# A change to a kernel

A Trainium2 kernel in Tile for eight cores. Each change is traced through the code before it is run; then its result is given, and at the end why.

## The inputs

From the reference program:

~~~python
kernel_name = 'mk_flamingo_gated_d1_seqx_r8_b95adf'
~~~

The reference program's inputs, by name, type and shape, before any split over the cores:

~~~text
x: bfloat16 [8, 128, 256]
ctx_2048: bfloat16 [8, 128, 256]
g_xattn: bfloat16 [1]
g_ffn: bfloat16 [1]
L0_xattn_ssm_kernel: bfloat16 [16, 256]
L0_xattn_D: bfloat16 [16]
L0_ffn_w_gate_up: bfloat16 [2048, 256]
L0_ffn_w_proj: bfloat16 [256, 1024]
~~~

## The kernel

This version passes the check below.

~~~python
import concourse.bass as bass
import concourse.tile as tile
from concourse import mybir
AX = ("core_a", "core_b", "hbm")
F32 = mybir.dt.float32
BF = mybir.dt.bfloat16
U16 = mybir.dt.uint16
ALU = mybir.AluOpType
ACTF = mybir.ActivationFunctionType
ENG = mybir.EngineType
GROUPS = [list(range(8))]
def input_shard_spec():
    return {
        "x": (None, AX, None),
        "ctx_2048": (None, AX, None),
        "L0_xattn_ssm_kernel": (AX, None),
        "L0_xattn_D": (AX,),
        "L0_ffn_w_gate_up": (AX, None),
        "L0_ffn_w_proj": (None, AX),
    }
def sub_ap(t, ap):
    return bass.AP(t.tensor, t.offset, [list(t.ap[0])] + [list(a) for a in ap])
def kernel(tc, ins, outs):
    nc = tc.nc
    V, A, PE, G, SP = nc.vector, nc.scalar, nc.tensor, nc.gpsimd, nc.sync
    x, ctx = ins["x"], ins["ctx_2048"]
    ker, dvec = ins["L0_xattn_ssm_kernel"], ins["L0_xattn_D"]
    wgu, wp = ins["L0_ffn_w_gate_up"], ins["L0_ffn_w_proj"]
    out = outs[0]
    with (
        tc.sbuf_pool(name="sb", bufs=1) as sb,
        tc.psum_pool(name="ps", bufs=1) as ps,
        tc.tile_pool(name="dr", bufs=1, space=bass.MemoryType.DRAM) as dr,
        tc.manual_schedule(engines={ENG.DVE, ENG.Activation, ENG.PE, ENG.Pool, ENG.SP}),
    ):
        C = sb.tile([128, 256], BF, name="C")
        X = sb.tile([128, 256], BF, name="X")
        WA = sb.tile([128, 8, 64], BF, name="WA")
        WB = sb.tile([128, 4, 64], BF, name="WB")
        Tl = sb.tile([128, 2, 128], BF, name="Tl")
        Td = sb.tile([128, 2, 128], BF, name="Td")
        gt = sb.tile([128, 2], BF, name="gt")
        dt_ = sb.tile([128, 2], BF, name="dt_")
        zero = sb.tile([2, 128], BF, name="zero")
        ones = sb.tile([128, 256], BF, name="ones")
        half = sb.tile([128, 1], F32, name="half")
        tpad = dr.tile([2, 384], BF, name="tpad")
        E = sb.tile([128, 256], BF, name="E")
        I = sb.tile([128, 128], BF, name="I")
        J = sb.tile([128, 128], BF, name="J")
        Zd = sb.tile([128, 128], BF, name="Zd")
        Zo = sb.tile([128, 128], BF, name="Zo")
        V.memset(zero[:], 0.0)
        V.memset(ones[:], 1.0)
        A.dma_start(out=tpad[:, 128:384], in_=ker[:, :])
        A.preload_act_table_set("silu_and_others")
        SP.dma_start(out=C[:], in_=ctx[:, :, :].rearrange("b c l -> (b c) l"))
        SP.dma_start(
            out=WA[:].rearrange("p (t g) e -> p t (g e)", t=2), in_=wgu[:, :].rearrange("(t p) d -> p t d", t=2)
        )
        A.dma_start(out=X[:], in_=x[:, :, :].rearrange("b c l -> (b c) l"))
        G.dma_start(out=tpad[:, 0:128], in_=zero[:])
        k_ = ker[:, :]
        SP.dma_start(out=Tl[:], in_=bass.AP(k_.tensor, k_.offset + 1, [[1, 128], [256, 2], [1, 128]]))
        A.dma_start(
            out=WB[:].rearrange("p (t g) e -> p t (g e)", t=2), in_=wp[:, :].rearrange("(t p) d -> p t d", t=2)
        )
        tp = tpad[:, :]
        SP.dma_start(out=Td[:], in_=bass.AP(tp.tensor, tp.offset + 1, [[1, 128], [384, 2], [1, 128]]))
        SP.dma_start(out=gt[:, 0:1], in_=ins["g_xattn"][:].unsqueeze(0).partition_broadcast(128))
        SP.dma_start(out=dt_[:], in_=dvec[:].unsqueeze(0).partition_broadcast(128))
        SP.dma_start(out=gt[:, 1:2], in_=ins["g_ffn"][:].unsqueeze(0).partition_broadcast(128))
        V.memset(half[:], -0.5)
        V.memset(Zo[:], -1.0 / 256)
        G.affine_select(
            out=E[:], in_=ones[:], pattern=[[-8, 2], [-16, 8], [0, 2], [-1, 8]],
            compare_op=ALU.is_equal, fill=0.0, base=0, channel_multiplier=1,
        )
        G.affine_select(
            out=I[:], in_=ones[:, 0:128], pattern=[[-1, 128]],
            compare_op=ALU.is_equal, fill=0.0, base=0, channel_multiplier=1,
        )
        G.affine_select(
            out=J[:], in_=ones[:, 0:128], pattern=[[1, 128]],
            compare_op=ALU.is_equal, fill=0.0, base=-127, channel_multiplier=1,
        )
        V.tensor_scalar(Zd[:], I[:], -1.0 / 256, None, ALU.add)
        mineA = sb.tile([128, 512], BF, name="mineA")
        mineB = sb.tile([128, 256], BF, name="mineB")
        everyA = sb.tile([128, 8, 512], BF, name="everyA")
        everyB = sb.tile([128, 8, 256], BF, name="everyB")
        fin = sb.tile([128, 256], BF, name="fin")
        allo = sb.tile([128, 8, 256], BF, name="allo")
        col = tc.collective(replica_groups=GROUPS, shared_outs=[everyA[:], everyB[:], allo[:]], sems=3)
        cc = col.__enter__()
        kps = ps.tile([128, 2, 256], F32, name="kps", tag="k")
        kx = sb.tile([128, 2, 256], BF, name="kx")
        kv = [sb.tile([128, 16, 64], BF, name=f"kv{t}") for t in range(2)]
        Cr = sb.tile([128, 2, 128], BF, name="Cr")
        V.tensor_copy(Cr[:], sub_ap(C[:, 127:], [[128, 2], [-1, 128]]))
        for t in range(2):
            PE.matmul(kps[:, t, :], Cr[:, t, :], E[:], start=True, stop=True)
        A.copy(kx[:, 0, :], kps[:, 0, :])
        A.copy(kx[:, 1, :], kps[:, 1, :])
        def quant_scales(W, n, nm):
            asum = sb.tile([128, n], F32, name="asum" + nm)
            sc = sb.tile([128, n], BF, name="sc" + nm)
            thr = sb.tile([128, n], F32, name="thr" + nm)
            aw = sb.tile([128, n, 64], BF, name="aw" + nm)
            V.tensor_reduce(asum[:], W[:], mybir.AxisListType.X, ALU.add, apply_absolute_value=True)
            V.tensor_scalar(sc[:], asum[:], 1.0 / 64, 1e-8, ALU.mult, ALU.max)
            V.tensor_scalar(thr[:], sc[:], 0.501953125, None, ALU.mult)
            V.tensor_scalar(aw[:].bitcast(U16), W[:].bitcast(U16), 0x7FFF, None, ALU.bitwise_and)
            return sc, thr, aw
        def quant_sign(W, n, nm, sc):
            sg = sb.tile([128, n, 64], BF, name="sg" + nm)
            A.activation(sg[:], W[:], ACTF.Sign)
            G.tensor_tensor(sg[:], sg[:], sub_ap(sc[:], [[1, n], [0, 64]]), ALU.mult)
            return sg
        def quant_fin(n, nm, thr, aw, sg):
            mk = sb.tile([128, n, 64], BF, name="mk" + nm)
            wq = sb.tile([128, n, 64], BF, name="wq" + nm)
            V.tensor_tensor(mk[:], aw[:], sub_ap(thr[:].bitcast(BF)[:, 1:], [[2, n], [0, 64]]), ALU.is_gt)
            V.tensor_tensor(wq[:], mk[:], sg[:], ALU.mult)
            return wq
        scA, thrA, awA = quant_scales(WA, 8, "A")
        sgA = quant_sign(WA, 8, "A", scA)
        def make_kv(t):
            src = kx[:, t, :]
            V.tensor_tensor(
                sub_ap(kv[t][:, :, :], [[64, 16], [8, 8], [1, 8]]),
                sub_ap(src, [[16, 16], [1, 8], [1, 8]]),
                sub_ap(src, [[16, 16], [0, 8], [1, 8]]),
                ALU.mult,
            )
        st = sb.tile([128, 6], F32, name="st")
        mv = sb.tile([128, 2], F32, name="mv")
        rs = sb.tile([128, 1], F32, name="rs")
        nm = sb.tile([128, 1], F32, name="nm")
        Q = sb.tile([128, 256], BF, name="Q")
        Xc = sb.tile([128, 256], BF, name="Xc")
        V.bn_stats(st[:], X[:])
        V.bn_aggr(mv[:], st[:])
        V.tensor_scalar(rs[:], mv[:, 1:2], 1e-5, None, ALU.add)
        G.tensor_tensor(rs[:], rs[:], half[:], ALU.pow)
        make_kv(0)
        V.scalar_tensor_tensor(nm[:], mv[:, 0:1], -1.0, rs[:], ALU.mult, ALU.mult)
        A.activation(Q[:], X[:], ACTF.Identity, bias=nm[:], scale=rs[:])
        qps = ps.tile([128, 2, 256], F32, name="qps", tag="k")
        qx = sb.tile([128, 2, 256], BF, name="qx")
        wqA = quant_fin(8, "A", thrA, awA, sgA)
        wtA = ps.tile([128, 512], BF, name="wtA", tag="w")
        wqf = wqA[:].rearrange("p g e -> p (g e)")
        for t in range(2):
            for k in range(2):
                PE.transpose(
                    wtA[:, k * 256 + t * 128:k * 256 + t * 128 + 128],
                    wqf[:, t * 256 + k * 128:t * 256 + k * 128 + 128], I[:],
                )
        A.copy(mineA[:], wtA[:])
        incA = cc.remote_dma_broadcast_einops(everyA[:], mineA[:], remote_sem=cc.sems[0], repeat="R p f -> S p R f")
        for t in range(2):
            PE.matmul(qps[:, t, :], Q[:, t * 128:(t + 1) * 128], E[:], start=True, stop=True)
        th = sb.tile([128, 2], F32, name="th")
        A.activation(th[:], gt[:], ACTF.Tanh)
        make_kv(1)
        df = sb.tile([128, 2], F32, name="df")
        dj = sb.tile([128, 2, 128], BF, name="dj")
        V.tensor_copy(df[:], dt_[:])
        for h in range(2):
            V.tensor_scalar(dj[:, h, :], J[:], df[:, h:h + 1], None, ALU.mult)
        V.tensor_tensor(Td[:], Td[:], dj[:], ALU.add)
        P = [sb.tile([128, 8, 8, 2, 8], BF, name=f"P{lt}") for lt in range(2)]
        y = [[ps.tile([128, 512], F32, name=f"y{lt}{h}", tag=f"b{lt * 2 + h}") for h in range(2)] for lt in range(2)]
        ys = [sb.tile([128, 512], BF, name=f"ys{lt}") for lt in range(2)]
        def kvh(t, h):
            return kv[t][:, h * 8:(h + 1) * 8, :].rearrange("p b e -> p (b e)")
        for h in range(2):
            PE.matmul(y[1][h][:], Tl[:, h, :], kvh(0, h), start=True, stop=False)
        for h in range(2):
            PE.matmul(y[0][h][:], Td[:, h, :], kvh(0, h), start=True, stop=True)
        for h in range(2):
            PE.matmul(y[1][h][:], Td[:, h, :], kvh(1, h), start=False, stop=True)
        A.activation(qx[:, 0, :], qps[:, 0, :], ACTF.Identity, scale=th[:, 0:1])
        A.activation(qx[:, 1, :], qps[:, 1, :], ACTF.Identity, scale=th[:, 0:1])
        A.activation(Xc[:], X[:], ACTF.Identity, bias=mv[:, 0:1], scale=-1.0)
        xc = [ps.tile([128, 128], F32, name=f"xc{t}", tag=f"xc{t}") for t in range(2)]
        nI = sb.tile([128, 128], BF, name="nI")
        G.tensor_scalar(nI[:], I[:], -1.0, None, ALU.mult)
        for t in range(2):
            PE.matmul(xc[t][:], Xc[:, t * 128:(t + 1) * 128], nI[:], start=True, stop=False)
        for lt in range(2):
            A.copy(ys[lt][:], y[lt][1][:])
            for h in range(2):
                yy = y[lt][0] if h == 0 else ys[lt]
                V.tensor_tensor(
                    P[lt][:, :, :, h, :].rearrange("p s b j -> p b s j"),
                    sub_ap(yy[:], [[64, 8], [8, 8], [1, 8]]),
                    sub_ap(qx[:, lt, h * 128:], [[16, 8], [1, 8], [1, 8]]),
                    ALU.mult,
                )
                for s in range(8):
                    for t in range(2):
                        PE.matmul(
                            sub_ap(xc[t][:, h * 8:], [[16, 8], [1, 8]]),
                            (Zd if t == lt else Zo)[:], P[lt][:, s, :, h, :],
                            start=False, stop=(lt == 1 and h == 1 and s == 7),
                        )
        scB, thrB, awB = quant_scales(WB, 4, "B")
        sgB = quant_sign(WB, 4, "B", scB)
        wqB = quant_fin(4, "B", thrB, awB, sgB)
        wtB = ps.tile([128, 256], BF, name="wtB", tag="w")
        wqf = wqB[:].rearrange("p g e -> p (g e)")
        yT = [sb.tile([128, 128], BF, name=f"yT{t}") for t in range(2)]
        sq = [sb.tile([128, 128], BF, name=f"sq{t}") for t in range(2)]
        V.tensor_copy(yT[0][:], xc[0][:])
        A.copy(yT[1][:], xc[1][:])
        for t in range(2):
            A.activation(sq[t][:], xc[t][:], ACTF.Square, scale=1.0 / 16)
        for t in range(2):
            PE.transpose(wtB[:, t * 128:t * 128 + 128], wqf[:, t * 128:t * 128 + 128], I[:])
        V.tensor_copy(mineB[:], wtB[:])
        incB = cc.remote_dma_broadcast_einops(everyB[:], mineB[:], remote_sem=cc.sems[1], repeat="R p f -> S p R f")
        cc.wait_inc(cc.sems[0], incA, acquire=[everyA[:]])
        cc.wait_inc(cc.sems[1], incB, acquire=[everyB[:]])
        g_, u_ = [], []
        var = ps.tile([128, 1], F32, name="var", tag="w")
        rs2 = sb.tile([128, 1], F32, name="rs2")
        for hf in range(2):
            for up in range(2):
                b_ = ps.tile([128, 512], F32, name=f"gu{hf}{up}", tag=f"b{hf * 2 + up}")
                (u_ if up else g_).append(b_)
                for k in range(2):
                    r = up * 4 + hf * 2
                    PE.matmul(
                        b_[:], yT[k][:], everyA[:, r:r + 2, k * 256:(k + 1) * 256],
                        start=(k == 0), stop=(k == 1),
                    )
                if hf == 0 and up == 0:
                    for t in range(2):
                        PE.matmul(var[:], sq[t][:], ones[:, 0:1], start=(t == 0), stop=(t == 1))
                    V.tensor_scalar(rs2[:], var[:], 1e-5, None, ALU.add)
                    G.tensor_tensor(rs2[:], rs2[:], half[:], ALU.pow)
        xn = ps.tile([128, 256], F32, name="xn", tag="k")
        xs = sb.tile([128, 256], F32, name="xs")
        sil = [sb.tile([128, 512], BF, name=f"sil{i}") for i in range(2)]
        hh = [sb.tile([128, 512], BF, name=f"hh{i}") for i in range(2)]
        hs = sb.tile([128, 512], BF, name="hs")
        ss = sb.tile([128, 2], F32, name="ss")
        hT = [sb.tile([128, 512], BF, name=f"hT{i}") for i in range(2)]
        hTp = [ps.tile([128, 512], BF, name=f"hTp{i}", tag=f"xc{i}") for i in range(2)]
        o = ps.tile([128, 256], F32, name="o", tag="w")
        rr = sb.tile([128, 1], F32, name="rr")
        def natural(lt):
            ncol = slice(lt * 128, (lt + 1) * 128)
            PE.matmul(xn[:, ncol], I[:], X[:, ncol], start=True, stop=False)
            for s in range(8):
                PE.matmul(
                    xn[:, ncol], P[lt][:, s, :, :, :].rearrange("p b h j -> p (b h j)"), I[:],
                    start=False, stop=(s == 7),
                )
        def flip(i):
            for q in range(4):
                PE.transpose(hTp[i][:, q * 128:(q + 1) * 128], hh[i][:, q * 128:(q + 1) * 128], I[:])
        def proj(i):
            for q in range(4):
                PE.matmul(
                    o[:], hT[i][:, q * 128:(q + 1) * 128], everyB[:, i * 4 + q, :],
                    start=(i == 0 and q == 0), stop=(i == 1 and q == 3),
                )
        for i in range(2):
            A.activation(sil[i][:], g_[i][:], ACTF.Silu, scale=rs2[:])
        natural(0)
        natural(1)
        V.scalar_tensor_tensor(hh[0][:], u_[0][:], rs2[:], sil[0][:], ALU.mult, ALU.mult)
        flip(0)
        A.activation(hs[:], hh[0][:], ACTF.Square, accum_out=ss[:, 0:1])
        V.scalar_tensor_tensor(hh[1][:], u_[1][:], rs2[:], sil[1][:], ALU.mult, ALU.mult)
        V.tensor_copy(hT[0][:], hTp[0][:])
        A.copy(xs[:], xn[:])
        flip(1)
        proj(0)
        A.activation(hs[:], hh[1][:], ACTF.Square, accum_out=ss[:, 1:2])
        V.tensor_copy(hT[1][:], hTp[1][:])
        proj(1)
        V.tensor_tensor(rr[:], ss[:, 0:1], ss[:, 1:2], ALU.add)
        V.tensor_scalar(rr[:], rr[:], 1.0 / 1024, 1.1920929e-07, ALU.mult, ALU.add)
        G.tensor_tensor(rr[:], rr[:], half[:], ALU.pow)
        G.tensor_tensor(rr[:], rr[:], th[:, 1:2], ALU.mult)
        V.scalar_tensor_tensor(fin[:], o[:], rr[:], xs[:], ALU.mult, ALU.add)
        inc = cc.remote_dma_broadcast_einops(allo[:], fin[:], remote_sem=cc.sems[2], repeat="R p f -> S p R f")
        cc.wait_inc(cc.sems[2], inc, acquire=[allo[:]])
        col.__exit__(None, None, None)
        for b in range(8):
            eng = SP if b % 2 == 0 else A
            eng.dma_start(
                out=out[b, :, :].rearrange("(r q) l -> q r l", q=16), in_=allo[b * 16:(b + 1) * 16, :, :]
            )
~~~

## The check

Each version is built for the chip and then run in the instruction-level simulator with its race detector on. The run must end, and the outputs must be finite and agree with the reference within bounds. A version can fail by a data race, a semaphore race, a deadlock, NaN or inf, wrong values, a read of memory that it has not written, or a refusal by the build. The simulator fills memory that was never written with NaN and refuses most reads of bytes that still belong to an earlier tile. Tile gives a tile its slot at its first write; tiles of one tag take their slots in the order in which the code first writes them, while other ready work may be reordered; a deadlock over slots is found when the kernel is built.

## Change 1, to the kernel above

~~~diff
--- before.py
+++ after.py
@@ -39,7 +39,8 @@
         WB = sb.tile([128, 4, 64], BF, name="WB")
         Tl = sb.tile([128, 2, 128], BF, name="Tl")
         Td = sb.tile([128, 2, 128], BF, name="Td")
-        gt = sb.tile([128, 2], BF, name="gt")
+        gx = sb.tile([128, 1], BF, name="gx")
+        gf = sb.tile([128, 1], BF, name="gf")
         dt_ = sb.tile([128, 2], BF, name="dt_")
         zero = sb.tile([2, 128], BF, name="zero")
         ones = sb.tile([128, 256], BF, name="ones")
@@ -47,29 +48,30 @@
         tpad = dr.tile([2, 384], BF, name="tpad")
         E = sb.tile([128, 256], BF, name="E")
         I = sb.tile([128, 128], BF, name="I")
-        J = sb.tile([128, 128], BF, name="J")
+        nI = sb.tile([128, 128], BF, name="nI")
+        dj = sb.tile([128, 2, 128], BF, name="dj")
         Zd = sb.tile([128, 128], BF, name="Zd")
         Zo = sb.tile([128, 128], BF, name="Zo")
+        V.memset(ones[:], 1.0)
         V.memset(zero[:], 0.0)
-        V.memset(ones[:], 1.0)
-        A.dma_start(out=tpad[:, 128:384], in_=ker[:, :])
+        SP.dma_start(out=C[:], in_=ctx[:, :, :].rearrange("b c l -> (b c) l"))
+        A.dma_start(
+            out=WA[:].rearrange("p (t g) e -> p t (g e)", t=2), in_=wgu[:, :].rearrange("(t p) d -> p t d", t=2)
+        )
         A.preload_act_table_set("silu_and_others")
-        SP.dma_start(out=C[:], in_=ctx[:, :, :].rearrange("b c l -> (b c) l"))
-        SP.dma_start(
-            out=WA[:].rearrange("p (t g) e -> p t (g e)", t=2), in_=wgu[:, :].rearrange("(t p) d -> p t d", t=2)
-        )
-        A.dma_start(out=X[:], in_=x[:, :, :].rearrange("b c l -> (b c) l"))
+        SP.dma_start(out=X[:], in_=x[:, :, :].rearrange("b c l -> (b c) l"))
+        G.dma_start(out=tpad[:, 128:384], in_=ker[:, :])
         G.dma_start(out=tpad[:, 0:128], in_=zero[:])
         k_ = ker[:, :]
         SP.dma_start(out=Tl[:], in_=bass.AP(k_.tensor, k_.offset + 1, [[1, 128], [256, 2], [1, 128]]))
-        A.dma_start(
-            out=WB[:].rearrange("p (t g) e -> p t (g e)", t=2), in_=wp[:, :].rearrange("(t p) d -> p t d", t=2)
-        )
+        SP.dma_start(out=dt_[:], in_=dvec[:].unsqueeze(0).partition_broadcast(128))
         tp = tpad[:, :]
         SP.dma_start(out=Td[:], in_=bass.AP(tp.tensor, tp.offset + 1, [[1, 128], [384, 2], [1, 128]]))
-        SP.dma_start(out=gt[:, 0:1], in_=ins["g_xattn"][:].unsqueeze(0).partition_broadcast(128))
-        SP.dma_start(out=dt_[:], in_=dvec[:].unsqueeze(0).partition_broadcast(128))
-        SP.dma_start(out=gt[:, 1:2], in_=ins["g_ffn"][:].unsqueeze(0).partition_broadcast(128))
+        SP.dma_start(out=gx[:], in_=ins["g_xattn"][:].unsqueeze(0).partition_broadcast(128))
+        SP.dma_start(
+            out=WB[:].rearrange("p (t g) e -> p t (g e)", t=2), in_=wp[:, :].rearrange("(t p) d -> p t d", t=2)
+        )
+        SP.dma_start(out=gf[:], in_=ins["g_ffn"][:].unsqueeze(0).partition_broadcast(128))
         V.memset(half[:], -0.5)
         V.memset(Zo[:], -1.0 / 256)
         G.affine_select(
@@ -80,11 +82,8 @@
             out=I[:], in_=ones[:, 0:128], pattern=[[-1, 128]],
             compare_op=ALU.is_equal, fill=0.0, base=0, channel_multiplier=1,
         )
-        G.affine_select(
-            out=J[:], in_=ones[:, 0:128], pattern=[[1, 128]],
-            compare_op=ALU.is_equal, fill=0.0, base=-127, channel_multiplier=1,
-        )
         V.tensor_scalar(Zd[:], I[:], -1.0 / 256, None, ALU.add)
+        V.tensor_scalar(nI[:], I[:], -1.0, None, ALU.mult)
         mineA = sb.tile([128, 512], BF, name="mineA")
         mineB = sb.tile([128, 256], BF, name="mineB")
         everyA = sb.tile([128, 8, 512], BF, name="everyA")
@@ -93,104 +92,123 @@
         allo = sb.tile([128, 8, 256], BF, name="allo")
         col = tc.collective(replica_groups=GROUPS, shared_outs=[everyA[:], everyB[:], allo[:]], sems=3)
         cc = col.__enter__()
-        kps = ps.tile([128, 2, 256], F32, name="kps", tag="k")
-        kx = sb.tile([128, 2, 256], BF, name="kx")
+        G.affine_select(
+            out=dj[:], in_=sub_ap(dt_[:], [[1, 2], [0, 128]]), pattern=[[0, 2], [1, 128]],
+            compare_op=ALU.is_equal, fill=0.0, base=-127, channel_multiplier=1,
+        )
+        warm = ps.tile([128, 256], F32, name="warm", tag="b3")
+        def spin(n):
+            for _ in range(n):
+                PE.matmul(warm[:], ones[:, 0:128], ones[:], start=True, stop=True)
+        kps = [ps.tile([128, 256], F32, name=f"kps{t}", tag=["k", "w"][t]) for t in range(2)]
+        kx = [sb.tile([128, 256], BF, name=f"kx{t}") for t in range(2)]
         kv = [sb.tile([128, 16, 64], BF, name=f"kv{t}") for t in range(2)]
         Cr = sb.tile([128, 2, 128], BF, name="Cr")
         V.tensor_copy(Cr[:], sub_ap(C[:, 127:], [[128, 2], [-1, 128]]))
-        for t in range(2):
-            PE.matmul(kps[:, t, :], Cr[:, t, :], E[:], start=True, stop=True)
-        A.copy(kx[:, 0, :], kps[:, 0, :])
-        A.copy(kx[:, 1, :], kps[:, 1, :])
-        def quant_scales(W, n, nm):
-            asum = sb.tile([128, n], F32, name="asum" + nm)
-            sc = sb.tile([128, n], BF, name="sc" + nm)
-            thr = sb.tile([128, n], F32, name="thr" + nm)
-            aw = sb.tile([128, n, 64], BF, name="aw" + nm)
-            V.tensor_reduce(asum[:], W[:], mybir.AxisListType.X, ALU.add, apply_absolute_value=True)
-            V.tensor_scalar(sc[:], asum[:], 1.0 / 64, 1e-8, ALU.mult, ALU.max)
-            V.tensor_scalar(thr[:], sc[:], 0.501953125, None, ALU.mult)
-            V.tensor_scalar(aw[:].bitcast(U16), W[:].bitcast(U16), 0x7FFF, None, ALU.bitwise_and)
-            return sc, thr, aw
-        def quant_sign(W, n, nm, sc):
-            sg = sb.tile([128, n, 64], BF, name="sg" + nm)
-            A.activation(sg[:], W[:], ACTF.Sign)
-            G.tensor_tensor(sg[:], sg[:], sub_ap(sc[:], [[1, n], [0, 64]]), ALU.mult)
-            return sg
-        def quant_fin(n, nm, thr, aw, sg):
-            mk = sb.tile([128, n, 64], BF, name="mk" + nm)
-            wq = sb.tile([128, n, 64], BF, name="wq" + nm)
-            V.tensor_tensor(mk[:], aw[:], sub_ap(thr[:].bitcast(BF)[:, 1:], [[2, n], [0, 64]]), ALU.is_gt)
-            V.tensor_tensor(wq[:], mk[:], sg[:], ALU.mult)
-            return wq
-        scA, thrA, awA = quant_scales(WA, 8, "A")
-        sgA = quant_sign(WA, 8, "A", scA)
-        def make_kv(t):
-            src = kx[:, t, :]
-            V.tensor_tensor(
+        spin(9)
+        for t in range(2):
+            PE.matmul(kps[t][:], Cr[:, t, :], E[:], start=True, stop=True)
+        spin(7)
+        for t in range(2):
+            A.copy(kx[t][:], kps[t][:])
+        def make_kv(t, eng):
+            eng.tensor_tensor(
                 sub_ap(kv[t][:, :, :], [[64, 16], [8, 8], [1, 8]]),
-                sub_ap(src, [[16, 16], [1, 8], [1, 8]]),
-                sub_ap(src, [[16, 16], [0, 8], [1, 8]]),
+                sub_ap(kx[t][:], [[16, 16], [1, 8], [1, 8]]),
+                sub_ap(kx[t][:], [[16, 16], [0, 8], [1, 8]]),
                 ALU.mult,
             )
+        class Quant:
+            def __init__(self, W, n, tag):
+                self.W, self.n = W, n
+                self.asum = sb.tile([128, n], F32, name="asum" + tag)
+                self.sc = sb.tile([128, n, 2], BF, name="sc" + tag)
+                self.hs = sb.tile([128, n, 2], BF, name="hs" + tag)
+                self.aw = sb.tile([128, n, 64], BF, name="aw" + tag)
+                self.sg = sb.tile([128, n, 64], BF, name="sg" + tag)
+                self.mk = sb.tile([128, n, 64], BF, name="mk" + tag)
+                self.wq = sb.tile([128, n, 64], BF, name="wq" + tag)
+            def v4(self, t):
+                return t[:].rearrange("p n (a b) -> p n a b", b=2)
+            def pair(self, t):
+                return sub_ap(t[:], [[2, self.n], [0, 32], [1, 2]])
+            def reduce(self):
+                V.tensor_reduce(self.asum[:], self.W[:], mybir.AxisListType.X, ALU.add, apply_absolute_value=True)
+            def sign(self):
+                A.activation(self.sg[:], self.W[:], ACTF.Sign)
+            def scale(self):
+                V.tensor_scalar(
+                    self.sc[:], sub_ap(self.asum[:], [[1, self.n], [0, 2]]), 1.0 / 64, 1e-8, ALU.mult, ALU.max
+                )
+            def halfscale(self):
+                V.tensor_scalar(self.hs[:], self.sc[:], 0.5, None, ALU.mult)
+            def absolute(self):
+                V.tensor_scalar(self.aw[:].bitcast(U16), self.W[:].bitcast(U16), 0x7FFF, None, ALU.bitwise_and)
+            def finish(self):
+                V.tensor_tensor(self.v4(self.mk), self.v4(self.aw), self.pair(self.hs), ALU.is_gt)
+                V.tensor_tensor(self.v4(self.sg), self.v4(self.sg), self.pair(self.sc), ALU.mult)
+                V.tensor_tensor(self.wq[:], self.mk[:], self.sg[:], ALU.mult)
+                return self.wq[:].rearrange("p g e -> p (g e)")
+        qa, qb = Quant(WA, 8, "A"), Quant(WB, 4, "B")
         st = sb.tile([128, 6], F32, name="st")
         mv = sb.tile([128, 2], F32, name="mv")
+        ve = sb.tile([128, 1], F32, name="ve")
         rs = sb.tile([128, 1], F32, name="rs")
         nm = sb.tile([128, 1], F32, name="nm")
         Q = sb.tile([128, 256], BF, name="Q")
         Xc = sb.tile([128, 256], BF, name="Xc")
+        th = sb.tile([128, 2], F32, name="th")
+        qa.reduce()
+        qa.sign()
         V.bn_stats(st[:], X[:])
+        qa.scale()
         V.bn_aggr(mv[:], st[:])
-        V.tensor_scalar(rs[:], mv[:, 1:2], 1e-5, None, ALU.add)
-        G.tensor_tensor(rs[:], rs[:], half[:], ALU.pow)
-        make_kv(0)
+        qa.halfscale()
+        V.tensor_scalar(ve[:], mv[:, 1:2], 1e-5, None, ALU.add)
+        G.tensor_tensor(rs[:], ve[:], half[:], ALU.pow)
+        make_kv(1, G)
+        make_kv(0, V)
+        V.tensor_tensor(Td[:], Td[:], dj[:], ALU.add)
         V.scalar_tensor_tensor(nm[:], mv[:, 0:1], -1.0, rs[:], ALU.mult, ALU.mult)
+        A.activation(Xc[:], X[:], ACTF.Identity, bias=mv[:, 0:1], scale=-1.0)
+        A.activation(th[:, 0:1], gx[:], ACTF.Tanh)
         A.activation(Q[:], X[:], ACTF.Identity, bias=nm[:], scale=rs[:])
-        qps = ps.tile([128, 2, 256], F32, name="qps", tag="k")
-        qx = sb.tile([128, 2, 256], BF, name="qx")
-        wqA = quant_fin(8, "A", thrA, awA, sgA)
-        wtA = ps.tile([128, 512], BF, name="wtA", tag="w")
-        wqf = wqA[:].rearrange("p g e -> p (g e)")
-        for t in range(2):
-            for k in range(2):
-                PE.transpose(
-                    wtA[:, k * 256 + t * 128:k * 256 + t * 128 + 128],
-                    wqf[:, t * 256 + k * 128:t * 256 + k * 128 + 128], I[:],
-                )
-        A.copy(mineA[:], wtA[:])
-        incA = cc.remote_dma_broadcast_einops(everyA[:], mineA[:], remote_sem=cc.sems[0], repeat="R p f -> S p R f")
-        for t in range(2):
-            PE.matmul(qps[:, t, :], Q[:, t * 128:(t + 1) * 128], E[:], start=True, stop=True)
-        th = sb.tile([128, 2], F32, name="th")
-        A.activation(th[:], gt[:], ACTF.Tanh)
-        make_kv(1)
-        df = sb.tile([128, 2], F32, name="df")
-        dj = sb.tile([128, 2, 128], BF, name="dj")
-        V.tensor_copy(df[:], dt_[:])
-        for h in range(2):
-            V.tensor_scalar(dj[:, h, :], J[:], df[:, h:h + 1], None, ALU.mult)
-        V.tensor_tensor(Td[:], Td[:], dj[:], ALU.add)
+        qa.absolute()
+        wqf = qa.finish()
         P = [sb.tile([128, 8, 8, 2, 8], BF, name=f"P{lt}") for lt in range(2)]
         y = [[ps.tile([128, 512], F32, name=f"y{lt}{h}", tag=f"b{lt * 2 + h}") for h in range(2)] for lt in range(2)]
         ys = [sb.tile([128, 512], BF, name=f"ys{lt}") for lt in range(2)]
         def kvh(t, h):
             return kv[t][:, h * 8:(h + 1) * 8, :].rearrange("p b e -> p (b e)")
+        qps = ps.tile([128, 2, 256], F32, name="qps", tag="k")
+        qx = sb.tile([128, 2, 256], BF, name="qx")
+        wtA = ps.tile([128, 512], BF, name="wtA", tag="w")
+        xc = [ps.tile([128, 128], F32, name=f"xc{t}", tag=f"xc{t}") for t in range(2)]
+        for h in range(2):
+            PE.matmul(y[0][h][:], Td[:, h, :], kvh(0, h), start=True, stop=True)
+        A.copy(ys[0][:], y[0][1][:])
+        for t in range(2):
+            PE.matmul(qps[:, t, :], Q[:, t * 128:(t + 1) * 128], E[:], start=True, stop=True)
+        for t in range(2):
+            A.activation(qx[:, t, :], qps[:, t, :], ACTF.Identity, scale=th[:, 0:1])
         for h in range(2):
             PE.matmul(y[1][h][:], Tl[:, h, :], kvh(0, h), start=True, stop=False)
-        for h in range(2):
-            PE.matmul(y[0][h][:], Td[:, h, :], kvh(0, h), start=True, stop=True)
+        for t in range(2):
+            for k in range(2):
+                PE.transpose(
+                    wtA[:, k * 256 + t * 128:k * 256 + t * 128 + 128],
+                    wqf[:, t * 256 + k * 128:t * 256 + k * 128 + 128], I[:],
+                )
+        A.copy(mineA[:], wtA[:])
+        incA = cc.remote_dma_broadcast_einops(everyA[:], mineA[:], remote_sem=cc.sems[0], repeat="R p f -> S p R f")
+        for t in range(2):
+            PE.matmul(xc[t][:], Xc[:, t * 128:(t + 1) * 128], nI[:], start=True, stop=False)
         for h in range(2):
             PE.matmul(y[1][h][:], Td[:, h, :], kvh(1, h), start=False, stop=True)
-        A.activation(qx[:, 0, :], qps[:, 0, :], ACTF.Identity, scale=th[:, 0:1])
-        A.activation(qx[:, 1, :], qps[:, 1, :], ACTF.Identity, scale=th[:, 0:1])
-        A.activation(Xc[:], X[:], ACTF.Identity, bias=mv[:, 0:1], scale=-1.0)
-        xc = [ps.tile([128, 128], F32, name=f"xc{t}", tag=f"xc{t}") for t in range(2)]
-        nI = sb.tile([128, 128], BF, name="nI")
-        G.tensor_scalar(nI[:], I[:], -1.0, None, ALU.mult)
-        for t in range(2):
-            PE.matmul(xc[t][:], Xc[:, t * 128:(t + 1) * 128], nI[:], start=True, stop=False)
+        A.copy(ys[1][:], y[1][1][:])
+        qb.sign()
+        A.activation(th[:, 1:2], gf[:], ACTF.Tanh)
         for lt in range(2):
-            A.copy(ys[lt][:], y[lt][1][:])
             for h in range(2):
                 yy = y[lt][0] if h == 0 else ys[lt]
                 V.tensor_tensor(
@@ -206,47 +224,50 @@
                             (Zd if t == lt else Zo)[:], P[lt][:, s, :, h, :],
                             start=False, stop=(lt == 1 and h == 1 and s == 7),
                         )
-        scB, thrB, awB = quant_scales(WB, 4, "B")
-        sgB = quant_sign(WB, 4, "B", scB)
-        wqB = quant_fin(4, "B", thrB, awB, sgB)
+            if lt == 0:
+                qb.reduce()
+        qb.scale()
+        qb.absolute()
+        qb.halfscale()
+        wqf = qb.finish()
         wtB = ps.tile([128, 256], BF, name="wtB", tag="w")
-        wqf = wqB[:].rearrange("p g e -> p (g e)")
         yT = [sb.tile([128, 128], BF, name=f"yT{t}") for t in range(2)]
         sq = [sb.tile([128, 128], BF, name=f"sq{t}") for t in range(2)]
-        V.tensor_copy(yT[0][:], xc[0][:])
-        A.copy(yT[1][:], xc[1][:])
+        for t in range(2):
+            A.copy(yT[t][:], xc[t][:])
         for t in range(2):
             A.activation(sq[t][:], xc[t][:], ACTF.Square, scale=1.0 / 16)
+        cc.wait_inc(cc.sems[0], incA, acquire=[everyA[:]])
+        var = ps.tile([128, 1], F32, name="var", tag="k")
+        rs2 = sb.tile([128, 1], F32, name="rs2")
+        gu = [[ps.tile([128, 512], F32, name=f"gu{hf}{up}", tag=f"b{hf * 2 + up}") for up in range(2)] for hf in range(2)]
+        def gate_up(hf, up):
+            r = up * 4 + hf * 2
+            for k in range(2):
+                PE.matmul(
+                    gu[hf][up][:], yT[k][:], everyA[:, r:r + 2, k * 256:(k + 1) * 256],
+                    start=(k == 0), stop=(k == 1),
+                )
         for t in range(2):
             PE.transpose(wtB[:, t * 128:t * 128 + 128], wqf[:, t * 128:t * 128 + 128], I[:])
-        V.tensor_copy(mineB[:], wtB[:])
+        V.tensor_scalar(mineB[:], wtB[:], th[:, 1:2], None, ALU.mult)
+        gate_up(0, 0)
+        for t in range(2):
+            PE.matmul(var[:], sq[t][:], ones[:, 0:1], start=(t == 0), stop=(t == 1))
+        V.tensor_scalar(rs2[:], var[:], 1e-5, None, ALU.add)
+        G.tensor_tensor(rs2[:], rs2[:], half[:], ALU.pow)
         incB = cc.remote_dma_broadcast_einops(everyB[:], mineB[:], remote_sem=cc.sems[1], repeat="R p f -> S p R f")
-        cc.wait_inc(cc.sems[0], incA, acquire=[everyA[:]])
         cc.wait_inc(cc.sems[1], incB, acquire=[everyB[:]])
-        g_, u_ = [], []
-        var = ps.tile([128, 1], F32, name="var", tag="w")
-        rs2 = sb.tile([128, 1], F32, name="rs2")
-        for hf in range(2):
-            for up in range(2):
-                b_ = ps.tile([128, 512], F32, name=f"gu{hf}{up}", tag=f"b{hf * 2 + up}")
-                (u_ if up else g_).append(b_)
-                for k in range(2):
-                    r = up * 4 + hf * 2
-                    PE.matmul(
-                        b_[:], yT[k][:], everyA[:, r:r + 2, k * 256:(k + 1) * 256],
-                        start=(k == 0), stop=(k == 1),
-                    )
-                if hf == 0 and up == 0:
-                    for t in range(2):
-                        PE.matmul(var[:], sq[t][:], ones[:, 0:1], start=(t == 0), stop=(t == 1))
-                    V.tensor_scalar(rs2[:], var[:], 1e-5, None, ALU.add)
-                    G.tensor_tensor(rs2[:], rs2[:], half[:], ALU.pow)
+        gate_up(0, 1)
+        gate_up(1, 0)
+        gate_up(1, 1)
         xn = ps.tile([128, 256], F32, name="xn", tag="k")
         xs = sb.tile([128, 256], F32, name="xs")
-        sil = [sb.tile([128, 512], BF, name=f"sil{i}") for i in range(2)]
-        hh = [sb.tile([128, 512], BF, name=f"hh{i}") for i in range(2)]
-        hs = sb.tile([128, 512], BF, name="hs")
-        ss = sb.tile([128, 2], F32, name="ss")
+        sil = [sb.tile([128, 256], BF, name=f"sil{i}") for i in range(4)]
+        hh = [sb.tile([128, 256], BF, name=f"hh{i}") for i in range(4)]
+        hs = sb.tile([128, 256], BF, name="hs")
+        ss = sb.tile([128, 4], F32, name="ss")
+        sm = sb.tile([128, 2], F32, name="sm")
         hT = [sb.tile([128, 512], BF, name=f"hT{i}") for i in range(2)]
         hTp = [ps.tile([128, 512], BF, name=f"hTp{i}", tag=f"xc{i}") for i in range(2)]
         o = ps.tile([128, 256], F32, name="o", tag="w")
@@ -260,39 +281,53 @@
                     start=False, stop=(s == 7),
                 )
         def flip(i):
-            for q in range(4):
-                PE.transpose(hTp[i][:, q * 128:(q + 1) * 128], hh[i][:, q * 128:(q + 1) * 128], I[:])
+            for q in range(2):
+                PE.transpose(
+                    hTp[i // 2][:, (i % 2) * 256 + q * 128:(i % 2) * 256 + (q + 1) * 128],
+                    hh[i][:, q * 128:(q + 1) * 128], I[:],
+                )
         def proj(i):
             for q in range(4):
                 PE.matmul(
                     o[:], hT[i][:, q * 128:(q + 1) * 128], everyB[:, i * 4 + q, :],
                     start=(i == 0 and q == 0), stop=(i == 1 and q == 3),
                 )
-        for i in range(2):
-            A.activation(sil[i][:], g_[i][:], ACTF.Silu, scale=rs2[:])
+        def silu(i):
+            sl = slice((i % 2) * 256, (i % 2) * 256 + 256)
+            A.activation(sil[i][:], gu[i // 2][0][:, sl], ACTF.Silu, scale=rs2[:])
+        def glu(i):
+            sl = slice((i % 2) * 256, (i % 2) * 256 + 256)
+            V.scalar_tensor_tensor(hh[i][:], gu[i // 2][1][:, sl], rs2[:], sil[i][:], ALU.mult, ALU.mult)
+        def square(i):
+            A.activation(hs[:], hh[i][:], ACTF.Square, scale=1.0 / 32, accum_out=ss[:, i:i + 1])
         natural(0)
         natural(1)
-        V.scalar_tensor_tensor(hh[0][:], u_[0][:], rs2[:], sil[0][:], ALU.mult, ALU.mult)
+        for i in range(4):
+            silu(i)
+        A.copy(xs[:], xn[:])
+        glu(0)
+        square(0)
         flip(0)
-        A.activation(hs[:], hh[0][:], ACTF.Square, accum_out=ss[:, 0:1])
-        V.scalar_tensor_tensor(hh[1][:], u_[1][:], rs2[:], sil[1][:], ALU.mult, ALU.mult)
+        glu(1)
+        square(1)
+        flip(1)
+        glu(2)
+        square(2)
+        flip(2)
         V.tensor_copy(hT[0][:], hTp[0][:])
-        A.copy(xs[:], xn[:])
-        flip(1)
+        glu(3)
+        square(3)
         proj(0)
-        A.activation(hs[:], hh[1][:], ACTF.Square, accum_out=ss[:, 1:2])
+        flip(3)
         V.tensor_copy(hT[1][:], hTp[1][:])
         proj(1)
-        V.tensor_tensor(rr[:], ss[:, 0:1], ss[:, 1:2], ALU.add)
-        V.tensor_scalar(rr[:], rr[:], 1.0 / 1024, 1.1920929e-07, ALU.mult, ALU.add)
-        G.tensor_tensor(rr[:], rr[:], half[:], ALU.pow)
-        G.tensor_tensor(rr[:], rr[:], th[:, 1:2], ALU.mult)
+        V.tensor_scalar(sm[:, 0:1], ss[:, 0:1], ss[:, 1:2], ss[:, 2:3], ALU.add, ALU.add)
+        V.tensor_scalar(sm[:, 1:2], sm[:, 0:1], ss[:, 3:4], 1.1920929e-07, ALU.add, ALU.add)
+        G.tensor_tensor(rr[:], sm[:, 1:2], half[:], ALU.pow)
         V.scalar_tensor_tensor(fin[:], o[:], rr[:], xs[:], ALU.mult, ALU.add)
-        inc = cc.remote_dma_broadcast_einops(allo[:], fin[:], remote_sem=cc.sems[2], repeat="R p f -> S p R f")
+        inc = cc.remote_dma_broadcast_einops(allo[:], fin[:], remote_sem=cc.sems[2], repeat="R (b q) l -> S (R q) b l", sizes={"q": 16})
         cc.wait_inc(cc.sems[2], inc, acquire=[allo[:]])
         col.__exit__(None, None, None)
-        for b in range(8):
-            eng = SP if b % 2 == 0 else A
-            eng.dma_start(
-                out=out[b, :, :].rearrange("(r q) l -> q r l", q=16), in_=allo[b * 16:(b + 1) * 16, :, :]
-            )
+        for half_, eng in ((0, SP), (1, A)):
+            bs = slice(half_ * 4, half_ * 4 + 4)
+            eng.dma_start(out=out[bs, :, :].rearrange("b p l -> p b l"), in_=allo[:, bs, :])
~~~

### Trace

1. Hunks in order.
 - Tiles: `gt` splits into `gx`, `gf`; `J` goes; `nI` and `dj` move up.
 - Loads: queues and order change. C, X, Tl, dt_, Td, gx, WB, gf are on SP, WA on ACT, and both `tpad` writes on Pool.
 - Selects: the J select goes, and `nI` is made on VectorE.
 - After `col.__enter__`: `dj` by `affine_select`, a `warm` PSUM tile in tag b3, `kps` split over tags k and w, `kx` split in two.
 - Quantiser: now a class with paired scales `[128, n, 2]`.
 - Middle: `make_kv(1, G)`, y[0] before qps, `ys` copies earlier, `th` in two writes.
 - Late: `var` moves from tag w to k, the wait on sems[0] precedes incB, and tanh of `g_ffn` is folded into `mineB`.
 - FFN: four 256-wide pieces, `ss` `[128, 4]`, new `sm`.
 - End: new einops pattern into `allo`, and two output DMAs.

2. Loads. Does Td read written bytes? Its last index is 1 + 127 + 127 = 255 in a row of 384. `tpad[:, 0:128]` comes from `zero` and `tpad[:, 128:384]` from `ker`, both issued before Td in program order, so Tile sees them as producers. Tl ends at ker column 255 of 256. Among these loads Pool waits for VectorE's memset of `zero`, and SP waits for Pool's DMAs, so no ring forms.

3. `dj`. The predicate is p + j - 127 == 0, with step 0 over h. Where it holds, the input `sub_ap(dt_[:], [[1, 2], [0, 128]])` supplies d[h]; elsewhere the fill is 0. For p = 0 the kept column is 127; for p = 64 it is 63; for p = 127 it is 0. That equals the old `J * df`. `dt_` is written by an SP DMA queued ahead of Td. All operands are in SBUF, so Pool may touch them. `V.tensor_tensor(Td[:], Td[:], dj[:], ALU.add)` is the only consumer.

4. PSUM slots. The tags are k, w, b0 to b3, xc0 and xc1, which makes eight banks of 2 KiB.
 - Tag k: kps0, qps, var, xn. qps waits for the copy to kx[0], var for the two qx activations, xn for the `rs2` add on VectorE.
 - Tag w: kps1, wtA, wtB, o. The readers ahead of each reuse are the kx[1] copy, the mineA copy and the mineB scaling.
 - Tag b3: warm, y11, gu11. `warm` has no reader, so in this slot only PE's own matmuls precede y11.
 - xc0/xc1 go from xc to hTp after yT and sq on ACT.

5. Can the engine orders close a ring, given manual scheduling on all five?
 - PE: spin, kps, spin, y[0], qps, y[1] open, wtA, xc open, y[1] close, xc sums, wtB, gate_up(0,0), var, the rest.
 - ACT: kx0, kx1, sign A, Xc, tanh, Q, ys0, qx, mineA, ys1, sign B, tanh, yT, sq.
 - ys0 needs y[0][1], which needs kv[0] and Td from VectorE. kv[0] needs only kx[0], and the Td add needs Pool's `dj`, issued before the pow.
 - Pool's pow needs `ve`, which VectorE issues before `make_kv(0, V)`. Then `nm` takes `rs`, and Q frees qps on PE.
 - wtA needs `qa.finish`, which depends on no PE work after kps. Every arrow points to earlier program positions.

6. Interleaved accumulation: y[1][h] is opened, then wtA and xc are written before y[1][h] closes. The Trainium skill's page on PSUM says a first matmul clears bits over its whole bank on the quadrants written. Here the banks are b2, b3, w, xc0 and xc1, all different, so the partial sums stand. Each `warm` matmul has `start=True`, and y11 reopens b3 with `start=True` as well.

7. Quantiser arithmetic. The old threshold kept the upper bf16 half of sc * 0.501953125, that is 0.5 * sc * (1 + 1/256) truncated. A mantissa m in [1, 2) grows by m/256, under one step of 1/128, so truncation returned 0.5 * sc. The new `hs` is the same number. `pair` walks [[2, n], [0, 32], [1, 2]], matching `v4` of shape [n, 32, 2]; for n = 8 the last group reads sc elements 14 and 15. Both copies were written by `scale`. Three free dims fit the instruction.

8. Folding tanh: `V.tensor_scalar(mineB[:], wtB[:], th[:, 1:2], None, ALU.mult)` has one PSUM tensor and one F32 pointer scalar. Is `th[:, 1:2]` written? ACT writes it from `gf` after `qb.sign()`. The value is equal in every partition, so the transpose does not matter. The only new effect is one bf16 rounding of the weights. `rr` no longer multiplies by it, so it is applied once.

9. Collective order. The wait on sems[0] now stands before incB. Each core sent A before that wait, and A depends on no B, so no core starves another. After it come wtB, gate_up(0,0), var, rs2 and then incB. Even if wait and send share Pool, rs2's inputs need only A's phase. One semaphore per broadcast remains.

10. FFN pieces. i = 0 uses gu[0] columns 0:256, i = 1 columns 256:512, i = 3 gu[1] columns 256:512. `flip(3)` writes hTp[1] at 256 and 384. hT[0] is copied after flips 0 and 1; proj(0) precedes flip(3) on PE and needs only hT[0], whose copy precedes `glu(3)`. Each `square` gives the sum of h²/1024; sm[:, 0] adds three columns and sm[:, 1] adds the fourth plus eps. All four columns are written. The pointer scalars share F32, as the skill's VectorE page demands.

11. Final exchange. `"R (b q) l -> S (R q) b l"` with q = 16 sends rank R's partition b*16+q to partition R*16+q, slot b. Rank 0, b = 0: partitions 0 to 15, slot 0. Rank 3, b = 4: source partitions 64 to 79, destination 48 to 63, slot 4. Rank 7, b = 7: source 112 to 127, destination 112 to 127, slot 7. The old output had out[b, r*16+q] = fin_r[b*16+q]; the new `allo[:, bs, :]` gives the same. All 128 × 8 rows are written once.

12. Is that pattern addressable? The skill's DMA page warns that an SBUF-side pattern whose later dim steps whole partitions is mis-addressed. If the helper emitted (q, b, l) as one source pattern, b would step 16 partitions. The printed line hands over names and `sizes`, and the lowering is not printed. Separate DMAs per b would be legal. This stays open as the main risk.

13. Output DMAs: slots 0:4 on SP and 4:8 on ACT, disjoint, following the wait that acquires `allo`. Their SBUF side steps partitions in dim 0 only.

14. Weighing: slots, orders, arithmetic and writers all hold on the printed lines. The riskiest new access is the partition-splitting broadcast into `allo`; its index map is closed by the `bs` output slices with `wait_inc(cc.sems[2], inc, acquire=[allo[:]])`, while its lowering is unseen. A failure there would be a refusal or wrong values. The forecast is a pass.

Verdict before the run: it passes the check (chance of passing: 75 in 100).

### Result

The version passed the check.

## Why change 1 passed

A near version read memory that it had not written, or went out of bounds:

~~~text
concourse.bass_interp.WorkerFailure: Worker process crashed during simulation: 1 (exit code 1), 2 (exit code 1), 3 (exit code 1), 4 (exit code 1), 5 (exit code 1), 6 (exit code 1), 7 (exit code 1), 8 (exit code 1)
Worker 1 raised RuntimeError: Attempt to read data for psum tensor hTp0_381 (id: 19) accessed memory that's potentially conflicting with
- xc0_234 (line 186, id: 10)
(The other workers' errors are in this exception's `raised`, and on stderr.)
~~~

From that version to this one:

~~~diff
--- before.py
+++ after.py
@@ -305,14 +305,17 @@
         for i in range(4):
             silu(i)
-        for i in range(4):
-            glu(i)
-            if i == 2:
-                V.tensor_copy(hT[0][:], hTp[0][:])
         A.copy(xs[:], xn[:])
-        for i in range(4):
-            square(i)
+        glu(0)
+        square(0)
         flip(0)
+        glu(1)
+        square(1)
         flip(1)
+        glu(2)
+        square(2)
         flip(2)
+        V.tensor_copy(hT[0][:], hTp[0][:])
+        glu(3)
+        square(3)
         proj(0)
         flip(3)
~~~

The place that the near version broke is `V.tensor_copy(hT[0][:], hTp[0][:])`. `hTp[0]` has tag `xc0`, the tag of the earlier `xc[0]`, and its only writers are the transposes of `flip(0)` and `flip(1)`: those fill columns 0 to 255 and 256 to 511 of the 512 that the copy reads. Both calls must come before the copy in the code.

The passing version writes `flip(0)`, `flip(1)`, `flip(2)` and then the copy, so all 512 columns have a writer, and Tile can order the copy after the transposes.

The near version put the copy inside the `glu` loop at `if i == 2`, ahead of every `flip`. No writer of `hTp[0]` stood before that read. Its message says that a read of `hTp0_381` hit memory that conflicts with `xc0_234`, the same slot's earlier tile; the blamed read is this copy, the only read of `hTp[0]` in the code.

The rule is from the check's text: a tile takes its slot at its first write, and most reads of bytes still owned by an earlier tile are refused.

`hT[1]` is safe in the same way: `flip(2)` and `flip(3)` both precede its copy.

The trace in hindsight. The forecast was right. Step 10 decided it with "hT[0] is copied after flips 0 and 1", backed by step 4's slot list. The final weighing ranked the broadcast as riskiest, which the near run does not bear out.

Step 10 is false in "needs only hT[0]": `proj(0)` also reads `everyB[:, i * 4 + q, :]`, slots 0 to 3, and writes `o`, whose tag w is free after the `mineB` scaling. Both are covered by earlier lines.

Step 9 allowed for a wait on Pool; by default `wait_inc` executes nothing. Step 12 rested on an unprinted lowering. The result settles that it builds and gives agreeing values in the simulator; the chip was not run.

To carry over. When copies of a PSUM tile are moved among the calls that fill it, check that every column read has its writer earlier in the code, above all where the tile reuses another tile's tag.
